# A change to a kernel

A Trainium2 kernel in Tile. Each change is traced through the code before it is run; then its result is given, and at the end why.

## The inputs

From the reference program:

~~~python
kernel_name = 'mk_sandwich_d1_jaxref_r2_a9e720'
_drawn_inputs = setup_inputs
def setup_inputs(seed: int=0):
    np.random.seed(seed)
    _w = jnp.asarray
    def _L0_attn_setup():
        import jax, jax.numpy as jnp
        import numpy as np
        H = 16
        W = 128
        NEG = -1000000000.0
        key = jax.random.key(seed)
        k1, k2 = jax.random.split(key)
        x = jax.random.normal(k1, (4, 2048, 512), dtype=jnp.float32)
        w_qkv = jax.random.normal(k2, (512, 1536), dtype=jnp.float32) * 0.02
        return {'x': x, 'w_qkv': w_qkv}
    _L0_attn_in = _L0_attn_setup()
    def _L0_ffn_setup():
        import jax, jax.numpy as jnp
        import numpy as np
        B, S, H, F, E = (8, 1024, 512, 2048, 8)
        INIT_LAMBDA = 0.2
        key = jax.random.key(seed)
        ks = jax.random.split(key, 12)
        std = 0.02
        return {'hidden_states': jax.random.normal(ks[0], (B, S, H), jnp.float32), 'gate_w1': jax.random.normal(ks[1], (H, H), jnp.float32) * 0.01, 'gate_b1': jnp.zeros((H,), jnp.float32), 'gate_w2': jax.random.normal(ks[2], (E, H), jnp.float32) * 0.01, 'gate_b2': jnp.full((E,), INIT_LAMBDA, jnp.float32), 'W1': jax.random.normal(ks[3], (F, H), jnp.float32) * std, 'b1': jax.random.normal(ks[4], (F,), jnp.float32) * std, 'W2': jax.random.normal(ks[5], (H, F), jnp.float32) * std, 'b2': jax.random.normal(ks[6], (H,), jnp.float32) * std, 'TW1': jax.random.normal(ks[7], (E, F, H), jnp.float32) * std, 'Tb1': jax.random.normal(ks[8], (E, F), jnp.float32) * std, 'TW2': jax.random.normal(ks[9], (E, H, F), jnp.float32) * std, 'Tb2': jax.random.normal(ks[10], (E, H), jnp.float32) * std}
    _L0_ffn_in = _L0_ffn_setup()
    _d = {'L0_attn_x': _L0_attn_in['x'], 'L0_attn_w_qkv': _L0_attn_in['w_qkv'], 'L0_ffn_gate_w1': _L0_ffn_in['gate_w1'], 'L0_ffn_gate_b1': _L0_ffn_in['gate_b1'], 'L0_ffn_gate_w2': _L0_ffn_in['gate_w2'], 'L0_ffn_gate_b2': _L0_ffn_in['gate_b2'], 'L0_ffn_W1': _L0_ffn_in['W1'], 'L0_ffn_b1': _L0_ffn_in['b1'], 'L0_ffn_W2': _L0_ffn_in['W2'], 'L0_ffn_b2': _L0_ffn_in['b2'], 'L0_ffn_TW1': _L0_ffn_in['TW1'], 'L0_ffn_Tb1': _L0_ffn_in['Tb1'], 'L0_ffn_TW2': _L0_ffn_in['TW2'], 'L0_ffn_Tb2': _L0_ffn_in['Tb2']}
    _x0 = _d['L0_attn_x']
    _d['L0_attn_x'] = jax.random.normal(jax.random.fold_in(jax.random.key(seed), 1), (4, 2048, 512), dtype=_x0.dtype)
    del _x0
    return _d
def setup_inputs(seed=0):
    import zlib
    import numpy as np
    out = dict(_drawn_inputs(seed))
    spreads = {'L0_ffn_gate_b1': (0.0, 0.737), 'L0_ffn_gate_b2': (0.20000000298023224, 0.2)}
    factors = {'L0_ffn_gate_w1': 3.548, 'L0_ffn_Tb1': 4.153, 'L0_ffn_Tb2': 2.72}
    for name, (base, spread) in spreads.items():
        noise = np.random.default_rng([zlib.crc32(name.encode()), seed]).standard_normal(out[name].shape)
        drawn = base * np.exp(spread * noise) if base else spread * noise
        out[name] = jnp.asarray(drawn.astype(out[name].dtype))
    for name, factor in factors.items():
        out[name] = (out[name] * factor).astype(out[name].dtype)
    return out
~~~

## The kernel

This version passes the check below. Parts that the changes do not touch are left out, as marked.

~~~python
from contextlib import ExitStack
import concourse.bass as bass
import concourse.tile as tile
from concourse import mybir
from concourse.bass import ts
from concourse.masks import make_identity
from concourse._compat import with_exitstack
F32 = mybir.dt.float32
AF = mybir.ActivationFunctionType
ALU = mybir.AluOpType
AX = mybir.AxisListType
PSUM = bass.MemoryType.PSUM
DRAM = bass.MemoryType.DRAM
P = 128
NB, L, D = 4, 2048, 512
H, E = 16, 32
W = 128
NW = L // W
KC = D // P
TB = 512
WB = TB // W
NBLK = L // TB
FF = 2048
NX = 8
FC = FF // P
HX = NX // 2
EPS = 1e-5
QSCALE = float(E) ** -0.5
@with_exitstack
def sandwich(ctx: ExitStack, tc: tile.TileContext, x, w_qkv, gw1, gb1, gw2, gb2, w1, b1, w2, b2, tw1, tb1, tw2, tb2, out):
    nc = tc.nc
    ctx.enter_context(tc.manual_schedule())
    const = ctx.enter_context(tc.tile_pool(name="const", bufs=1))
    small = ctx.enter_context(tc.tile_pool(name="small", bufs=4))
    mix = ctx.enter_context(tc.tile_pool(name="mix", bufs=2))
    wp = ctx.enter_context(tc.tile_pool(name="wp", bufs=1))
    dram = ctx.enter_context(tc.tile_pool(name="dram", bufs=1, space=DRAM))
    NBK = NB * NBLK
    NWA = NB * NW
    NS = NWA * KC
    HC = FC // 2
    Q = D // 2
    ident = const.tile([P, P], F32, name="ident")
    mhalf = const.tile([P, 1], F32, name="mhalf")
    g_all = [const.tile([P, NX], F32, name=f"g{b}") for b in range(NB)]
    mb1_all = [const.tile([P, FC], F32, name=f"mb1_{b}") for b in range(NB)]
    gw1_sb = const.tile([P, KC, D], F32, name="gw1_sb")
    gw2_sb = const.tile([P, KC, NX], F32, name="gw2_sb")
    gb1_sb = const.tile([P, KC], F32, name="gb1_sb")
    gb2_row = const.tile([P, NX], F32, name="gb2_row")
    gb2_col = const.tile([NX, 1], F32, name="gb2_col")
    b1_sb = const.tile([P, FC], F32, name="b1_sb")
    tb1_sb = const.tile([P, NX, FC], F32, name="tb1_sb")
    tb2_sb = const.tile([NX + 1, D], F32, name="tb2_sb")
    gcb = const.tile([NX + 1, P], F32, name="gcb")
    x1_d = {W_: dram.tile([P, D], F32, name=f"x1d_{W_}") for W_ in range(NWA)}
    xT_d = {K: dram.tile([P, KC, TB], F32, name=f"xTd_{K}") for K in range(NBK)}
    m1_d = {
        (b, c, i): dram.tile([P, 2, n, Q], F32, name=f"m1d_{b}_{c}_{i}")
# ... lines 60 to 63 left out
    m2_d = {b: dram.tile([P, 7, HC, Q], F32, name=f"m2d_{b}") for b in range(NB)}
    mb2_d = {b: dram.tile([P, D], F32, name=f"mb2d_{b}") for b in range(NB)}
    A11, A12, S1, S2, S4, S3, A22 = range(7)
    def stats(src, tag):
        st = small.tile([P, 6], F32, tag="st", name=f"st_{tag}")
        nc.vector.bn_stats(st, src)
        mv = small.tile([P, 2], F32, tag="mv", name=f"mv_{tag}")
        nc.vector.bn_aggr(mv, st)
        ve = small.tile([P, 1], F32, tag="ve", name=f"ve_{tag}")
        nc.gpsimd.tensor_scalar(ve, mv[:, 1:2], EPS, None, ALU.add)
        rs = small.tile([P, 1], F32, tag="rs", name=f"rs_{tag}")
        nc.gpsimd.tensor_tensor(rs, ve, mhalf, ALU.pow)
        return mv, rs
    def normalize(dst, src, sm):
        mv, rs = sm
        nc.vector.tensor_scalar(dst, src, mv[:, 0:1], rs, ALU.subtract, ALU.mult)
    def mixer():
# ... lines 81 to 83 left out
        def halves(t):
            return t.rearrange("(h c) p d -> c p h d", h=2)
        def load(n):
            b, s, c, e = todo[n]
            base, exps = ((w1, tw1), (w2, tw2))[s]
            if e == 0:
                acc = mix.tile([P, 2, D], F32, tag="acc", name=f"acc_{b}_{s}_{c}")
                nc.sync.dma_start(acc, halves(base)[c])
                accs[b, s, c] = acc
            et = mix.tile([P, 2, D], F32, tag="exps", bufs=4, name=f"exps_{b}_{s}_{c}_{e}")
            nc.sync.dma_start(et, halves(exps[e])[c])
            ets[n] = et
        def store(b, s, c, acc, sums):
            rows = acc.rearrange("p h (q d) -> p h q d", d=Q)
            if s == 0:
                early, later = (m1_d[b, c - c % 2, i][:, c % 2] for i in range(2))
                nc.sync.dma_start(early[:, A11 : A12 + 1, :], rows[:, 0])
                nc.sync.dma_start(early[:, S1 : S2 + 1, :], sums[:, 0:2, :])
                nc.sync.dma_start(later[:, S4 - 4, :], sums[:, 2, :])
                nc.sync.dma_start(later[:, S3 - 4 : A22 - 3, :], rows[:, 1])
            else:
                nc.sync.dma_start(m2_d[b][:, A11 : A12 + 1, c, :], rows[:, :, 0, :])
                nc.sync.dma_start(m2_d[b][:, S1 : S4 + 1, c, :], sums)
                nc.sync.dma_start(m2_d[b][:, S3 : A22 + 1, c, :], rows[:, :, 1, :])
# ... lines 108 to 110 left out
        for n, (b, s, c, e) in enumerate(todo):
# ... lines 112 to 119 left out
            if e == NX - 1:
# ... lines 121 to 123 left out
                sums = mix.tile([P, 3, Q], F32, tag="sums", bufs=1, name=f"sums_{b}_{s}_{c}")
# ... lines 125 to 132 left out
    def gate_matmuls(pm, xT, oc, kcs=range(KC)):
        for kc in kcs:
            nc.tensor.matmul(pm, lhsT=gw1_sb[:, kc, ts(oc, P)], rhs=xT[:, kc, :], start=(kc == 0), stop=(kc == KC - 1))
    def gate_sum(pm, K, oc, hsum, spare):
        hr = spare(f"hr_{K}_{oc}")
        k = 2 * (K % NBLK)
        nc.scalar.activation(hr, pm, AF.Relu, bias=gb1_sb[:, oc : oc + 1], accum_out=hsum[:, oc, k : k + 1])
    def gate_quarter_sum(K, row, col, src, dst):
        k = 2 * (K % NBLK) + col
        for f in range(2):
            oc = 2 * row + f
            nc.scalar.activation(
                dst[:, f, :],
                src[:, f, :],
                AF.Relu,
                bias=gb1_sb[:, oc : oc + 1],
                accum_out=hsum_of[K // NBLK][:, oc, k : k + 1],
            )
    def gate_half(pm, xT, ocs, kcs):
        for n, oc in enumerate(ocs):
            for kc in kcs[n]:
                nc.tensor.matmul(
                    pm[:, n * Q : (n + 1) * Q],
                    lhsT=gw1_sb[:, kc, ts(oc, P)],
                    rhs=xT[:, kc, :],
                    start=(n == kc == 0),
                    stop=True,
                    skip_group_check=True,
                )
    def gate_half_sum(pm, ocs, col, spare):
        hr = spare(f"hrl_{ocs[0]}_{col}")
        for n, oc in enumerate(ocs):
            part = slice(n * Q, (n + 1) * Q)
            nc.scalar.activation(
                hr[:, part],
                pm[:, part],
                AF.Relu,
                bias=gb1_sb[:, oc : oc + 1],
                accum_out=hsum_of[NB - 1][:, oc, col : col + 1],
            )
    def gate_end(b, hsum, bank, spare):
        hm = small.tile([P, KC], F32, tag="hm", name=f"hm_{b}")
        parts = small.tile([P, KC, NX], F32, tag="parts", bufs=1, name=f"parts_{b}")
        part = small.tile([P, NX], F32, tag="part", bufs=1, name=f"part_{b}")
        gc = small.tile([NX, 1], F32, tag="gc", name=f"gc_{b}")
        ones_of = []
        def means():
            ones_of.append(spare(f"ones_{b}")[:, :P])
            nc.gpsimd.memset(ones_of[0], 1.0)
            nc.vector.tensor_reduce(hm, hsum, AX.X, ALU.add)
            nc.vector.tensor_tensor(parts, gw2_sb, hm.unsqueeze(2).to_broadcast([P, KC, NX]), ALU.mult)
            nc.vector.tensor_reduce(part, parts.rearrange("p k e -> p e k"), AX.X, ALU.add)
        def experts():
            ones = ones_of[0]
            pg = bank(f"pg_{b}")
            nc.tensor.matmul(pg[:, :NX], lhsT=ones, rhs=part, start=True, stop=True)
            nc.tensor.matmul(pg[:NX, NX : NX + 1], lhsT=part, rhs=ones[:, :1], start=True, stop=True)
            nc.vector.scalar_tensor_tensor(gc, pg[:NX, NX : NX + 1], 1.0 / L, gb2_col, ALU.mult, ALU.add)
            nc.vector.scalar_tensor_tensor(g_all[b], pg[:, :NX], 1.0 / L, gb2_row, ALU.mult, ALU.add)
            nc.vector.tensor_copy(gcb[:NX, :], gc.to_broadcast([NX, P]))
        def first_biases():
            mb1 = mb1_all[b]
            weighted = spare(f"weighted_{b}")[:, : NX * FC].rearrange("p (e c) -> p e c", e=NX)
            nc.vector.tensor_tensor(weighted, tb1_sb, g_all[b].unsqueeze(2).to_broadcast([P, NX, FC]), ALU.mult)
            nc.vector.tensor_reduce(mb1, weighted.rearrange("p e c -> p c e"), AX.X, ALU.add)
            nc.vector.tensor_tensor(mb1, mb1, b1_sb, ALU.add)
        def second_biases():
            pb = bank(f"pb_{b}")
            nc.tensor.matmul(pb, lhsT=gcb, rhs=tb2_sb, start=True, stop=True)
            mb2 = spare(f"mb2s_{b}")
            nc.vector.tensor_copy(mb2, pb)
            nc.sync.dma_start(mb2_d[b], mb2)
        return means, experts, first_biases, second_biases
    win = {}
    oT_last = const.tile([P, KC, P], F32, name="oT_last")
    hsum_of = {
        b: const.tile([P, KC, 2 * NBLK], F32, name=f"hsum_{b}") for b in range(NB)
    }
    def out_transposes(W_, pt):
        for g in range(KC):
            nc.tensor.transpose(pt[:, g, :], win[W_]["oT"][:, g, :], ident)
    def out_scaled(W_, pt):
        st = win[W_]
        rden = small.tile([P, H], F32, tag="rden", name=f"rden_{W_}")
        nc.vector.reciprocal(rden, st["den"])
        a = st["a"]
        nc.vector.tensor_tensor(
            a.rearrange("p (h e) -> p h e", e=E),
            pt.rearrange("p g (r e) -> p (g r) e", e=E),
            rden.unsqueeze(2).to_broadcast([P, H, E]),
            ALU.mult,
        )
        st["sb"] = stats(a, f"b{W_}")
    def residual(W_):
        st = win[W_]
        x1 = st["x1"]
        normalize(x1, st["a"], st["sb"])
        nc.vector.tensor_tensor(x1, x1, st["x"], ALU.add)
        nc.sync.dma_start(x1_d[W_], x1)
        st["sc"] = stats(x1, f"c{W_}")
    def normed(W_):
        st = win[W_]
        normalize(st["xn2"], st["x1"], st["sc"])
    def xn2_transposes(W_, pt):
        for kc in range(KC):
            nc.tensor.transpose(pt[:, kc, :], win[W_]["xn2"][:, ts(kc, P)], ident)
    def xn2_store(W_, pt):
        K, w = divmod(W_, WB)
        xo = win[W_]["xo"]
        nc.scalar.copy(xo, pt)
        nc.sync.dma_start(xT_d[K][:, :, ts(w, P)], xo)
        del win[W_]
    xT_of, tT_of, w1_of = {}, {}, {}
    def load_block(K):
        xT_of[K] = wp.tile([P, KC, TB], F32, tag="w0", name=f"fxT_{K}")
        nc.sync.dma_start(xT_of[K], xT_d[K])
    def quarters(K):
        xT = xT_of[K]
        return [xT[:, 2 * i : 2 * i + 2, j * Q : (j + 1) * Q] for i in range(2) for j in range(2)]
    def right_sums(K):
        b11, b12, b21, b22 = quarters(K)
        t = tT_of[K] = wp.tile([P, 4, 2, Q], F32, tag="w1", name=f"tT_{K}")
        nc.vector.tensor_tensor(t[:, 0], b12, b11, ALU.subtract)
        nc.vector.tensor_tensor(t[:, 2], b22, b12, ALU.subtract)
        nc.vector.tensor_tensor(t[:, 1], b22, t[:, 0], ALU.subtract)
        nc.vector.tensor_tensor(t[:, 3], b21, t[:, 1], ALU.subtract)
    def load_first(b, c, i, pool, tag):
        w1_of[c, i] = pool.tile([P, 2, (4, 3)[i], Q], F32, tag=tag, name=f"w1_{c}_{i}_{b}")
        nc.sync.dma_start(w1_of[c, i], m1_d[b, c, i])
    def hidden(cc, K, pool):
        if cc in (0, HC):
            t = wp.tile([P, 3, 2, Q], F32, tag="s1" if cc == 0 else "s2", name=f"u{cc}_{K}")
            return t[:, :2].rearrange("p f h t -> p f (h t)")
        return pool.tile([P, 2, TB], F32, tag=f"u{cc}", name=f"u{cc}_{K}")
    us = {}
    blend = mixer()
    with ExitStack() as actx:
        qkvp = actx.enter_context(tc.tile_pool(name="qkvp", bufs=2))
        work = actx.enter_context(tc.tile_pool(name="work", bufs=2))
        ps_s = actx.enter_context(tc.tile_pool(name="ps_s", bufs=2, space=PSUM))
        ps_t = actx.enter_context(tc.tile_pool(name="ps_t", bufs=3, space=PSUM))
        ps_m = actx.enter_context(tc.tile_pool(name="ps_m", bufs=1, space=PSUM))
        def load_tile(K, t, tag, bufs):
            b, k = divmod(K, NBLK)
            xt = qkvp.tile([P, D], F32, tag=tag, bufs=bufs, name=f"{tag}_{K}_{t}")
            nc.sync.dma_start(xt, x[b, k * TB + t * P : k * TB + (t + 1) * P])
            return xt
# ... lines 280 to 282 left out
        wqkv = [wp.tile([P, KC, D], F32, tag=f"w{i}", name=f"wqkv_{i}") for i in range(3)]
# ... lines 284 to 289 left out
        def load_rest():
            nc.sync.dma_start(gw1_sb, gw1.rearrange("(k p) o -> p k o", p=P))
            nc.sync.dma_start(gw2_sb, gw2.rearrange("(k p) e -> p k e", p=P))
            nc.sync.dma_start(gb1_sb, gb1)
            nc.sync.dma_start(gb2_row, gb2.rearrange("e o -> o e").to_broadcast([P, NX]))
            nc.sync.dma_start(gb2_col, gb2)
            nc.sync.dma_start(b1_sb, b1)
            nc.sync.dma_start(tb1_sb, tb1)
            nc.sync.dma_start(tb2_sb[:NX, :], tb2)
            nc.sync.dma_start(tb2_sb[NX : NX + 1, :], b2)
        def norm_stats(K, t):
            xs_of[K, t] = stats(x_of[K, t], f"a{K}_{t}")
        def norm_tile(K, t):
            xn = xn_of[K, t] = x_of.pop((K, t))
            normalize(xn, xn, xs_of.pop((K, t)))
        def place_tile(K, t, evac, then=None):
            if t == 0:
                xnT_of[K] = qkvp.tile([P, KC, TB], F32, tag="xnT", bufs=2, name=f"xnT_{K}")
            pt = ps_t.tile([P, KC, P], F32, tag="pt", name=f"pt_a{K}_{t}")
            xn = xn_of.pop((K, t))
            for kc in range(KC):
                nc.tensor.transpose(pt[:, kc, :], xn[:, ts(kc, P)], ident)
            if then is None:
                evac(xnT_of[K][:, :, ts(t, P)], pt)
            else:
                then.append(lambda: evac(xnT_of[K][:, :, ts(t, P)], pt))
        def projection(K, i):
            if i == 0 and K % 2 == 0:
                return wp.tile([P, KC, TB], F32, tag="q0", name=f"q_{K}")
            return qkvp.tile([P, KC, TB], F32, tag="qkv"[i], bufs=2 if i else 1, name=f"{'qkv'[i]}_{K}")
        def left_factors(i):
            w = wqkv[i] if i < 3 else gw1_sb
            l11, l12, l21, l22 = (w[:, 2 * j : 2 * j + 2, h * Q : (h + 1) * Q] for h in range(2) for j in range(2))
            if i < 3:
                s = wp.tile([P, 3, 2, Q], F32, tag=("w3", "s1", "s2")[i], name=f"wsum_{i}")
            else:
                s = qkvp.tile([P, 3, 2, Q], F32, tag="gsum", bufs=1, name="gsum")
            nc.vector.tensor_tensor(s[:, 0], l21, l22, ALU.add)
            nc.vector.tensor_tensor(l21, l11, l21, ALU.subtract)
            nc.vector.tensor_tensor(s[:, 1], s[:, 0], l11, ALU.subtract)
            nc.vector.tensor_tensor(s[:, 2], l12, s[:, 1], ALU.subtract)
            lefts[i] = {"11": l11, "12": l12, "22": l22, "S1": s[:, 0], "S2": s[:, 1], "S3": l21, "S4": s[:, 2]}
        def right_factors(K, part, i=0):
            x = (gT_of if i == 3 else xnT_of)[K]
            K = (K, i == 3)
            r11, r12, r21, r22 = (x[:, 2 * i : 2 * i + 2, j * Q : (j + 1) * Q] for i in range(2) for j in range(2))
            if part == 0:
                t = wp.tile([P, 3, 2, Q], F32, tag="tx", name=f"tx_{K[0]}_{K[1]}")
# ... lines 338 to 345 left out
        PAIRS = 4 * (NWA - 5)
# ... lines 347 to 356 left out
        def paired(K, i, u, half):
            if u not in chain and half == 0:
                bank[1] = ps_t.tile([P, KC, P], F32, tag="pt", name=f"pm_{K}_{i}_{u}").rearrange(
                    "p (a b) t -> p a (b t)", a=2
                )
            elif u == 1 and half == 0:
                bank[0] = ps_m.tile([P, 2, Q], F32, tag="pm", name=f"pm_{K}_{i}_{u}")
# ... lines 364 to 379 left out
            def to(row, col):
                if i == 2:
                    row, col = col, row
                return d[K][:, 2 * row : 2 * row + 2, col * Q : (col + 1) * Q]
            def put(at, n):
                if i == 0:
                    nc.scalar.mul(to(*at), bank[n], QSCALE)
                else:
                    nc.scalar.copy(to(*at), bank[n])
            def add(at, n, other):
                if i == 0:
                    nc.vector.scalar_tensor_tensor(to(*at), bank[n], QSCALE, to(*other), ALU.mult, ALU.add)
                else:
                    nc.vector.tensor_tensor(to(*at), bank[n], to(*other), ALU.add)
# ... lines 394 to 407 left out
        def product(K, i, u, half, key=0):
            l, r, begins, _, _ = products[u]
            if begins and half == 0 and key:
                sc = ps_s.tile([P, 2, TB], F32, tag="sc", name=f"pm_{K}_{i}_{u}")
                bank[key] = sc[:, 0, :].rearrange("p (a b) -> p a b", a=2)
            elif begins and half == 0:
                bank[0] = ps_m.tile([P, 2, Q], F32, tag="pm", name=f"pm_{K}_{i}_{u}")
# ... lines 415 to 450 left out
        def span_of(W_):
            b, w = divmod(W_, NW)
            lo, hi = max(w - 1, 0), min(w + 1, NW - 1)
            return b * NW + lo, hi - lo + 1
        def open_window(W_):
            win[W_] = {
                "nm": small.tile([P, H], F32, tag="nm", name=f"nm_{W_}"),
                "den": small.tile([P, H], F32, tag="den", name=f"den_{W_}"),
# ... lines 459 to 464 left out
            win[W_] |= {
                **dict.fromkeys(("a", "x1", "xn2"), work.tile([P, D], F32, tag="x1", name=f"x1_{W_}")),
                "oT": work.tile([P, KC, P], F32, tag="oT", name=f"oT_{W_}"),
                "xo": work.tile([P, KC, P], F32, tag="xo", name=f"xo_{W_}"),
                "x": load_tile(W_ // WB, W_ % WB, "xr", 2),
            }
        def scores(i):
# ... lines 472 to 481 left out
            scs = [ps_s.tile([P, 2, TB], F32, tag="sc", name=f"sc_{i}_{u}") for u in range(2)]
# ... lines 483 to 498 left out
        def exponentials(i, heads):
# ... lines 500 to 503 left out
            for r in heads:
                h = g * 4 + r
                pr = work.tile([P, 3 * W], F32, tag="pr", bufs=4, name=f"pr_{i}_{r}")
# ... lines 507 to 514 left out
        def turn(i, j):
            W_, g = divmod(i, KC)
            st = win[W_]
            pt = ps_t.tile([P, 4, W], F32, tag="pt", name=f"ptp_{i}_{j}")
            for r in range(4):
                nc.tensor.transpose(pt[:, r, :], st["pr"][g * 4 + r][:, ts(j, W)], ident)
            prT = work.tile([P, 4, W], F32, tag="prT", bufs=6, name=f"prT_{i}_{j}")
            if j == 2 and 12 <= i < 16:
                nc.vector.tensor_copy(prT, pt)
            else:
                nc.scalar.copy(prT, pt)
            st["prT"][g, j] = prT
        def values(i, n):
# ... lines 528 to 530 left out
            if n == 0 or i == 0:
                bank["po"] = ps_t.tile([P, KC, P], F32, tag="pt", name=f"po_{i}")
# ... lines 533 to 551 left out
        slots = range(-16, NS + 64)
# ... lines 553 to 581 left out
        def spare(name):
            return work.tile([P, TB], F32, tag="hr", name=name)
        def spare_bank(name):
            return ps_t.tile([P, KC, P], F32, tag="pt", name=name).rearrange("p k t -> p (k t)")
        def load_gate(K):
            gT_of[K] = qkvp.tile([P, KC, TB], F32, tag="xnT", bufs=2, name=f"gT_{K}")
            nc.sync.dma_start(gT_of[K], xT_d[K])
        def gate_tile(K, oc, half):
            if half == 0:
                bank[0] = ps_m.tile([P, TB], F32, tag="pm", name=f"pmg_{K}_{oc}")
            gate_matmuls(bank[0], gT_of[K], oc, range(2 * half, 2 * half + 2))
# ... lines 593 to 646 left out
        def load_gate_half():
            gT_of[NBK - 1] = qkvp.tile([P, KC, Q], F32, tag="xnT", bufs=2, name="gT_half")
            nc.sync.dma_start(gT_of[NBK - 1], xT_d[NBK - 1][:, :, :Q])
        def gate_half_tile(ocs, half):
            if half == 0:
                bank[0] = ps_m.tile([P, TB], F32, tag="pm", name=f"pmgl_{ocs[0]}")
            gate_half(bank[0], gT_of[NBK - 1], ocs, (range(KC), ()) if half == 0 else ((), range(KC)))
# ... lines 654 to 660 left out
        def via_pt(fill, use, W_, tag, then=None):
            pt = ps_t.tile([P, KC, P], F32, tag="pt", name=f"{tag}_{W_}")
            fill(W_, pt)
            if then is None:
                use(W_, pt)
            else:
                then.append(lambda: use(W_, pt))
        for W_ in range(NWA - 1):
            i = 4 * W_ + (5 if 4 * W_ + 3 < PAIRS else 4)
            mid[i].insert(0, lambda W_=W_: via_pt(out_transposes, out_scaled, W_, "pto"))
            rest[i + 1].append(lambda W_=W_: residual(W_))
            rest[i + 2].append(lambda W_=W_: normed(W_))
            mid[i + 3].append(lambda W_=W_, a=aux[i + 3]: via_pt(xn2_transposes, xn2_store, W_, "ptx", a))
        first[232].append(lambda: load_block(0))
        first[232].append(lambda: load_first(0, 0, 1, wp, "w3"))
# ... lines 676 to 680 left out
        def restore():
            whole["21"] = spare("w1_21").rearrange("p (f d) -> p f d", f=2)
            nc.vector.tensor_tensor(whole["21"], w1_of[0, 0][:, :, A11], w1_of[0, 1][:, :, S3 - 4], ALU.subtract)
        def early(n, half):
            cc, f = HC * (n // 2), n % 2
            if half == 0:
                bank[0] = ps_m.tile([P, TB], F32, tag="pm", name=f"pme_{n}")
# ... lines 688 to 705 left out
        def restore_gate():
            nc.vector.tensor_tensor(lefts[3]["S3"], lefts[3]["11"], lefts[3]["S3"], ALU.subtract)
# ... lines 708 to 715 left out
        idle = ps_m.tile([P, P], F32, tag="pm", name="idle")
        def keep_busy(n):
            for _ in range(n):
                nc.tensor.matmul(idle, lhsT=ident, rhs=ident, start=True, stop=True)
        keep_busy(10)
        norm_stats(0, 0)
        def one(u, i):
            key = (1, 2, 0)[i]
            for half in range(2):
                product(0, i, u, half, key)
            produced(0, i, u, key)
        for t in range(WB):
# ... lines 728 to 759 left out
        MIXED = (1, 0, 1, 1, 2, 1, 1, 2, 2, 1, 1, 1, 2, 1, 2, 2)
# ... lines 761 to 799 left out
    with ExitStack() as fctx:
        wts = fctx.enter_context(tc.tile_pool(name="wts", bufs=1, reuse_waits="tile"))
        io = fctx.enter_context(tc.tile_pool(name="io", bufs=2, reuse_waits="tile"))
        ps_x = fctx.enter_context(tc.tile_pool(name="ps_x", bufs=2, space=PSUM, reuse_waits="tile"))
        ps_y = fctx.enter_context(tc.tile_pool(name="ps_y", bufs=1, space=PSUM, reuse_waits="tile"))
        x1s, t1s, w2s, mb2_of = {}, {}, {}, {}
        sets = [(K, c) for K in range(NBK) for c in range(0, HC, 2)]
        def home(c, i):
            return (wp, (("w2", "w3"), ("q0", "tx"))[c // 2][i]) if c < 4 else (wts, f"w1_{c}_{i}")
        def left(n, which):
            i, j = divmod(which, 4)
            return w1_of[sets[n][1], i][:, :, j]
        def product(bank, factor, right, start):
            for f in range(2):
                for kc in range(2):
                    nc.tensor.matmul(
                        bank[:, f, :],
                        lhsT=factor[:, f, kc * P : (kc + 1) * P],
                        rhs=right[:, kc, :],
                        start=(start and f == 0 and kc == 0),
                        stop=True,
                        skip_group_check=True,
                    )
        def gelu(K, c, u, half, src):
            for f in range(2):
                nc.scalar.activation(
                    u[:, f, half * Q : (half + 1) * Q],
                    src[:, f, :],
                    AF.Gelu_apprx_tanh,
                    bias=mb1_all[K // NBLK][:, c + f : c + f + 1],
                )
        def begin(n):
            K, c = sets[n]
            b11, b12, b21, b22 = quarters(K)
            for cc in (c, c + HC):
                us[cc] = hidden(cc, K, wts)
            S = {
                "u": us[c],
                "u_": us[c + HC],
                "X": ps_x.tile([P, 2, Q], F32, tag="x", name=f"px_{n}"),
                "Z": ps_x.tile([P, 2, Q], F32, tag="z", name=f"pz_{n}"),
            }
            S["Y"] = ps_y.tile([P, 2, Q], F32, tag="y", bufs=1, name=f"py_{n}")
            S["v"] = io.tile([P, 2, Q], F32, tag="cp", bufs=4, name=f"cpv_{n}")
            product(S["X"], left(n, A11), b11, True)
            if n == 1:
                Y = S["Y"].rearrange("p a b -> p (a b)")
                nc.tensor.matmul(Y, lhsT=ident, rhs=xT_of[K][:, 0, :], start=True, stop=True)
            nc.scalar.copy(S["Y"], S["X"])
            product(S["Z"], left(n, S1), tT_of[K][:, 0], True)
            nc.scalar.copy(S["v"], S["Z"])
            return S
        def middle(n, S, before, step):
            K, c = sets[n]
            b11, b12, b21, b22 = quarters(K)
            t, X, Z = tT_of[K], S["X"], S["Z"]
            product(S["Y"], left(n, A12), b21, False)
            step()
            product(X, left(n, S2), t[:, 1], False)
            S["b"] = io.tile([P, 2, Q], F32, tag="cp", bufs=4, name=f"cpb_{n}")
            nc.scalar.copy(S["b"], X)
            if before:
                end(*before)
            gelu(K, c, S["u"], 0, S["Y"])
            product(Z, left(n, S4), b22, False)
            step()
            nc.vector.tensor_tensor(S["b"], Z, S["b"], ALU.add)
            product(X, left(n, S3), t[:, 2], False)
            step()
            nc.vector.tensor_tensor(S["v"], X, S["v"], ALU.add)
            step()
        def end(n, S):
            K, c = sets[n]
            product(S["X"], left(n, A22), tT_of[K][:, 3], False)
            gelu(K, c, S["u"], 1, S["b"])
            gelu(K, c + HC, S["u_"], 1, S["v"])
            gelu(K, c + HC, S["u_"], 0, S["X"])
            more_sums(K, c)
        def more_sums(K, c):
            b12, b22 = us[c][:, :, Q:], us[c + HC][:, :, Q:]
            t1s[c] = wts.tile([P, 2, Q], F32, tag=f"t1_{c}", name=f"t1_{c}_{K}")
            nc.gpsimd.tensor_tensor(t1s[c], b12, us[c][:, :, :Q], ALU.subtract)
            nc.gpsimd.tensor_tensor(b12, b22, b12, ALU.subtract)
            b, k = divmod(K, NBLK)
            if k == NBLK - 1 and b + 1 < NB:
                for i in range(2):
                    load_first(b + 1, c, i, *home(c, i))
        order = [A11, S1, A12, S2, S4, S3, A22]
        def load_second(g):
            K, j = divmod(g, 7)
            if K < NBK:
                w2s[g] = wts.tile([P, HC, Q], F32, tag="w2s", bufs=3, name=f"w2s_{g}")
                nc.sync.dma_start(w2s[g], m2_d[K // NBLK][:, order[j]])
        def product2(K, j, bank, right, start, closing=None, tiles=range(2)):
            w = w2s[7 * K + j]
            for c in range(HC):
                if c == 2 and closing:
                    end(*closing)
                for t in tiles:
                    nc.tensor.matmul(
                        bank[:, t, :],
                        lhsT=right(c - c % 2)[:, c % 2, ts(t, P)],
                        rhs=w[:, c, :],
                        start=(start and c == 0 and t == tiles[0]),
                        stop=True,
                        skip_group_check=True,
                    )
            load_second(7 * K + j + 3)
        def bank2(tag, name):
            return ps_y.tile([P, 2, Q], F32, tag=tag, name=name)
        def second(K, closing, steps, load_x1):
            mb = mb2_of[K // NBLK]
            mlo, mhi = (mb[:, i * Q : (i + 1) * Q].unsqueeze(1).to_broadcast([P, 2, Q]) for i in range(2))
            y = {h: io.tile([P, 2, D], F32, tag=f"y{h}", bufs=1, name=f"y{h}_{K}") for h in range(2)}
            (c11, c21), (c12, c22) = ((y[h][:, :, :Q], y[h][:, :, Q:]) for h in range(2))
            add = lambda out, bank, other: nc.vector.tensor_tensor(out, bank, other, ALU.add)
            b11 = lambda c: us[c][:, :, :Q]
            t3 = lambda c: us[c][:, :, Q:]
            b21 = lambda c: us[c + HC][:, :, :Q]
            b22 = lambda c: us[c + HC][:, :, Q:]
            t1 = lambda c: t1s[c]
            X, Z, Y = bank2("x2", f"px2_{K}"), bank2("z2", f"pz2_{K}"), bank2("y2", f"py2_{K}")
            product2(K, 0, X, b11, True, closing)
            add(c11, X, mlo)
            steps()
            yield
            product2(K, 1, Z, t1, True)
            add(c22, Z, mhi)
            steps()
            yield
            product2(K, 2, Y, b21, True)
            for c in range(0, HC, 2):
                nc.gpsimd.tensor_tensor(t1s[c], b22(c), t1s[c], ALU.subtract)
            add(c11, Y, c11)
            steps()
            yield
            product2(K, 3, X, t1, False)
            for c in range(0, HC, 2):
                nc.gpsimd.tensor_tensor(b21(c), b21(c), t1s[c], ALU.subtract)
            add(c12, X, mlo)
            steps()
            yield
            product2(K, 4, Z, b22, False)
            add(c12, Z, c12)
            steps()
            load_x1(K, 2)
            load_x1(K, 3)
            if K + 1 == NBK:
                for t in range(2):
                    load_x1(K, t, "cp", 4)
            yield
            product2(K, 5, X, t3, False)
            add(c21, X, mhi)
            add(c22, X, c22)
            steps()
            yield
            Y = bank2("y2", f"py2b_{K}")
            if K + 1 < NBK:
                product2(K, 6, Y, b21, True)
                for t in range(2):
                    pending.append((K, t + 2, y[1][:, t, :], stats(y[1][:, t, :], f"d{K}_{t + 2}")))
                add(c21, Y, c21)
                steps()
                for t in range(2):
                    pending.append((K, t, y[0][:, t, :], stats(y[0][:, t, :], f"d{K}_{t}")))
                yield
                return
            Z = bank2("z2", f"pz2b_{K}")
            product2(K, 6, Y, b21, True, tiles=(0,))
            product2(K, 6, Z, b21, True, tiles=(1,))
            for t in range(2):
                standard(K, t + 2, y[1][:, t, :], stats(y[1][:, t, :], f"d{K}_{t + 2}"))
            halves = [small.tile([P, 2, 6], F32, tag="halves", bufs=2, name=f"halves_{t}") for t in range(2)]
            for t in range(2):
                nc.vector.bn_stats(halves[t][:, 0, :], c11[:, t])
            def summed(t, bank):
                nc.vector.tensor_tensor(c21[:, t], bank[:, t, :], c21[:, t], ALU.add)
                nc.vector.bn_stats(halves[t][:, 1, :], c21[:, t])
                mv = small.tile([P, 2], F32, tag="mv", name=f"mv_e{t}")
                nc.vector.bn_aggr(mv, halves[t])
                rs = small.tile([P, 1], F32, tag="rs", name=f"rs_e{t}")
                nc.gpsimd.tensor_scalar(rs, mv[:, 1:2], EPS, None, ALU.add)
                nc.gpsimd.tensor_tensor(rs, rs, mhalf, ALU.pow)
                return mv, rs
            sm = summed(0, Y)
            for t in range(2):
                finish(K, t + 2, y[1][:, t, :])
            normalize(y[0][:, 0, :], y[0][:, 0, :], sm)
            sm = summed(1, Z)
            finish(K, 0, y[0][:, 0, :])
            normalize(y[0][:, 1, :], y[0][:, 1, :], sm)
            finish(K, 1, y[0][:, 1, :])
            yield
        def load_x1(K, t, tag="x1", bufs=2):
            x1s[K, t] = io.tile([P, D], F32, tag=tag, bufs=bufs, name=f"fx1_{K}_{t}")
            nc.sync.dma_start(x1s[K, t], x1_d[K * WB + t])
        def standard(K, t, y, sm):
            mv, rs = sm
            shift = small.tile([P, 1], F32, tag="shift", name=f"shift_{K}_{t}")
            nc.gpsimd.tensor_scalar(shift, mv[:, 0:1], rs, -1.0, ALU.mult, ALU.mult)
            nc.scalar.activation(y, y, AF.Identity, bias=shift, scale=rs)
        def finish(K, t, y):
            b, k = divmod(K, NBLK)
            x1 = x1s.pop((K, t))
            nc.vector.tensor_tensor(x1, x1, y, ALU.add)
            nc.sync.dma_start(out[b, k * TB + t * P : k * TB + (t + 1) * P], x1)
        last = NWA - 1
        gT_last = []
        places = [io.tile([P, 2, D], F32, tag=f"y{h}", bufs=1, name=f"last_{h}") for h in range(2)]
        win[last] |= {
            "a": places[0][:, 0, :],
            "xo": places[0][:, 1, :].rearrange("p (k t) -> p k t", t=P),
            "x1": places[1][:, 0, :],
            "xn2": places[1][:, 1, :],
            "x": io.tile([P, D], F32, tag="x1", name="x_last"),
        }
        def in_bank(fill, use):
            pt = bank2("x2", f"pl_{use.__name__}").rearrange("p a (b t) -> p (a b) t", t=P)
            fill(last, pt)
            use(last, pt)
        def spare(name):
            return io.tile([P, 2, Q], F32, tag="cp", bufs=4, name=name).rearrange("p a b -> p (a b)")
        def spare_bank(name):
            return ps_x.tile([P, 2, Q], F32, tag="x", name=name).rearrange("p a b -> p (a b)")
        def load_gate_last():
            gT_last.append(wp.tile([P, KC, Q], F32, tag="w0", name="gT_last"))
            nc.sync.dma_start(gT_last[0], xT_d[NBK - 1][:, :, Q:])
        def gate_last(n):
            ocs = (2 * n, 2 * n + 1)
            pm = ps_x.tile([P, 2, Q], F32, tag="xz"[n], name=f"pmg_last_{n}").rearrange("p a b -> p (a b)")
            gate_half(pm, gT_last[0], ocs, (range(KC), range(KC)))
            gate_half_sum(pm, ocs, 2 * NBLK - 1, spare)
        means, experts, first_biases, second_biases = gate_end(NB - 1, hsum_of[NB - 1], spare_bank, spare)
        hooks = {
            ("set", 0): [lambda: in_bank(out_transposes, out_scaled)],
            ("set", 1): [lambda: residual(last)],
            ("set", 2): [lambda: normed(last)],
            ("set", 3): [lambda: in_bank(xn2_transposes, xn2_store)],
            ("product", 0, 0): [load_gate_last],
            ("product", 0, 2): [lambda: gate_last(0), lambda: gate_last(1)],
            ("product", 0, 4): [means],
            ("product", 0, 5): [experts, first_biases],
            ("product", 1, 0): [second_biases],
        }
        for c in range(0, HC, 2):
            for i in range(2):
                if c > 2:
                    load_first(0, c, i, *home(c, i))
        nc.sync.dma_start(win[last]["x"], x[NB - 1, L - P :])
        for g in range(3):
            load_second(g)
        pending, normed_y = [], []
        def mixing(*counts):
            counts = iter(counts)
            def steps():
                for _ in range(next(counts)):
                    next(blend, None)
            return steps
        for K in range(NBK):
            b, k = divmod(K, NBLK)
            if k == 0:
                mb2_of[b] = io.tile([P, D], F32, tag="mb2", bufs=1, name=f"mb2_{b}")
                nc.sync.dma_start(mb2_of[b], mb2_d[b])
            before = None
            for c in range(0, HC, 2):
                n = K * (HC // 2) + c // 2
                if n == 0:
                    for cc in (0, HC):
                        for f in range(2):
                            bias = mb1_all[0][:, cc + f : cc + f + 1]
                            nc.scalar.activation(us[cc][:, f, :], us[cc][:, f, :], AF.Gelu_apprx_tanh, bias=bias)
                    more_sums(0, 0)
                    for f in hooks[("set", 0)]:
                        f()
                    continue
                S = begin(n)
                if n < 2:
                    step = mixing(0, 0, 0, 0)
                elif K == 0 or (k == NBLK - 1 and b + 1 < NB):
                    step = mixing(0, 1, 0, 1)
                else:
                    step = mixing(*((2, 1, 1, 1) if c == 2 else (1, 1, 1, 1)))
                middle(n, S, before, step)
                before = (n, S)
                for p in normed_y:
                    finish(*p)
                for p in normed_y:
                    if p[1] >= 2:
                        load_x1(p[0], p[1] - 2)
                normed_y.clear()
                for p in pending[:2]:
                    standard(*p)
                    normed_y.append(p[:3])
                del pending[:2]
                for f in hooks.get(("set", n), ()):
                    f()
            for j, _ in enumerate(second(K, before, mixing(3, 2, 3, 2, 2, 3, 2), load_x1)):
                if j == (0 if K else 3) and K + 1 < NBK:
                    load_block(K + 1)
                if j == (2 if K else 5) and K + 1 < NBK:
                    right_sums(K + 1)
                for f in hooks.get(("product", K, j), ()):
                    f()
_INS = ["x", "w_qkv", "gw1", "gb1", "gw2", "gb2", "w1", "b1", "w2", "b2", "tw1", "tb1", "tw2", "tb2"]
def kernel(
    L0_attn_x,
    L0_attn_w_qkv,
    L0_ffn_gate_w1,
    L0_ffn_gate_b1,
    L0_ffn_gate_w2,
    L0_ffn_gate_b2,
    L0_ffn_W1,
    L0_ffn_b1,
    L0_ffn_W2,
    L0_ffn_b2,
    L0_ffn_TW1,
    L0_ffn_Tb1,
    L0_ffn_TW2,
    L0_ffn_Tb2,
):
    import numpy as np
    import concourse.bacc as bacc
    from concourse.bass_utils import run_bass_kernel_spmd
    a = np.asarray
    laid = {
        "x": a(L0_attn_x),
        "w_qkv": a(L0_attn_w_qkv),
        "gw1": a(L0_ffn_gate_w1).T,
        "gb1": a(L0_ffn_gate_b1).reshape(KC, P).T,
        "gw2": a(L0_ffn_gate_w2).T,
        "gb2": a(L0_ffn_gate_b2).reshape(NX, 1),
        "w1": a(L0_ffn_W1).reshape(FC, P, KC, P).transpose(0, 3, 2, 1).reshape(FC, P, D),
        "b1": a(L0_ffn_b1).reshape(FC, P).T,
        "w2": a(L0_ffn_W2).T.reshape(FC, P, D),
        "b2": a(L0_ffn_b2).reshape(1, D),
        "tw1": a(L0_ffn_TW1).reshape(NX, FC, P, KC, P).transpose(0, 1, 4, 3, 2).reshape(NX, FC, P, D),
        "tb1": a(L0_ffn_Tb1).reshape(NX, FC, P).transpose(2, 0, 1),
        "tw2": a(L0_ffn_TW2).transpose(0, 2, 1).reshape(NX, FC, P, D),
        "tb2": a(L0_ffn_Tb2),
    }
    nc = bacc.Bacc("TRN2", target_bir_lowering=False, num_devices=1)
    arrays, args = {}, []
    for name in _INS:
        arr = np.ascontiguousarray(laid[name])
        arrays[f"in_{name}"] = arr
        args.append(nc.dram_tensor(f"in_{name}", arr.shape, mybir.dt.from_np(arr.dtype), kind="ExternalInput").ap())
    args.append(nc.dram_tensor("out_0", (NB, L, D), F32, kind="ExternalOutput").ap())
    with tile.TileContext(nc) as tc:
        sandwich(tc, *args)
    r = run_bass_kernel_spmd(nc, [arrays], core_ids=[0])
    return r.results[0]["out_0"]
~~~

## The check

Each version is built for the chip and then run in the instruction-level simulator with its race detector on. The run must end, and the outputs must be finite and agree with the reference within bounds. A version can fail by a data race, a semaphore race, a deadlock, NaN or inf, wrong values, a read of memory that it has not written, or a refusal by the build. The simulator fills memory that was never written with NaN and refuses most reads of bytes that still belong to an earlier tile. Tile gives a tile its slot at its first write; tiles of one tag take their slots in the order in which the code first writes them, while other ready work may be reordered; a deadlock over slots is found when the kernel is built.

## Change 1, to the kernel above

~~~diff
--- before.py
+++ after.py
@@ -1031,11 +1031,10 @@
             gate_half_sum(pm, ocs, 2 * NBLK - 1, spare)
         means, experts, first_biases, second_biases = gate_end(NB - 1, hsum_of[NB - 1], spare_bank, spare)
         hooks = {
-            ("set", 0): [lambda: in_bank(out_transposes, out_scaled)],
-            ("set", 1): [lambda: residual(last)],
-            ("set", 2): [lambda: normed(last)],
-            ("set", 3): [lambda: in_bank(xn2_transposes, xn2_store)],
-            ("product", 0, 0): [load_gate_last],
+            ("set", 1): [lambda: in_bank(out_transposes, out_scaled)],
+            ("set", 2): [lambda: residual(last)],
+            ("set", 3): [lambda: normed(last)],
+            ("product", 0, 0): [lambda: in_bank(xn2_transposes, xn2_store), load_gate_last],
             ("product", 0, 2): [lambda: gate_last(0), lambda: gate_last(1)],
             ("product", 0, 4): [means],
             ("product", 0, 5): [experts, first_biases],
@@ -1069,8 +1068,6 @@
                             bias = mb1_all[0][:, cc + f : cc + f + 1]
                             nc.scalar.activation(us[cc][:, f, :], us[cc][:, f, :], AF.Gelu_apprx_tanh, bias=bias)
                     more_sums(0, 0)
-                    for f in hooks[("set", 0)]:
-                        f()
                     continue
                 S = begin(n)
                 if n < 2:
~~~

### Trace

1. Hunk 1 (`hooks`): the four stages of the last attention window each move one place later. `out_transposes/out_scaled` goes from set 0 to set 1, `residual` from 1 to 2, and `normed` from 2 to 3. `in_bank(xn2_transposes, xn2_store)` goes from set 3 to `("product", 0, 0)`, ahead of `load_gate_last`. Touched, among others: `ps_y` tag "x2" (one slot), `io` tags "y0" and "y1" (one slot each, through `places`), `small` stats tags, `xT_d[15]`, and `wp` tag "w0". Hunk 2 removes the loop in the `n == 0` branch that called `hooks[("set", 0)]`.

2. Does the removed loop leave a missing key? `("set", 0)` no longer exists, and its only unguarded lookup is gone with it. The remaining lookups use `hooks.get(..., ())`. Closed.

3. Trips of the set loop with K = 0: HC = 8, so c = 0, 2, 4, 6 gives n = 0, 1, 2, 3. n = 0 takes `continue`. n = 1 runs `begin`, `middle` and then the hook: `pl_out_scaled` takes "x2" and `out_scaled` writes `a = places[0][:, 0, :]`. n = 2 runs `residual`, which reads `a` and `x` and writes `places[1][:, 0, :]`. n = 3 runs `normed`, which writes `places[1][:, 1, :]`. Each stage reads what the previous set wrote, under the same `win[last]` names, so data reaches each reader in order.

4. Do the statistics survive one more set? `stats` tags in `small` have 4 slots. `pending` is empty during K = 0's sets, so `standard` makes no tiles there, and the printed mixer lines make none in `small`. `sb` and `sc` are each consumed one set later, as before. No problem appears here.

5. The moved `xn2` hook. `second(0, ...)` runs up to its first `yield` before hook `("product", 0, 0)`. That stretch contains `X, Z, Y = bank2("x2", f"px2_{K}"), ...`, `product2(K, 0, X, b11, True, closing)` and `add(c11, X, mlo)`. So `px2_0` gets its first write, and with it the single "x2" slot, before the hook. That can happen because `pl_out_scaled` was finished in set 1.

6. Question: may `pl_xn2_store` be written at that point? Its tag is "x2" in `ps_y`, opened with `bufs=1`, and `bank2` overrides nothing. `px2_0` is still in use: later come `product2(K, 3, X, t1, False)`, `add(c12, X, mlo)`, `product2(K, 5, X, t3, False)`, `add(c21, X, mhi)` and `add(c22, X, c22)`. The transposes therefore wait for accesses that the code issues afterwards. `tc.manual_schedule()` suggests the written order stands, which would block TensorE on its own later matmuls. A scheduler free to move ready work could perhaps run those matmuls first, so this alone might depend on reordering.

7. Second slot: `add(c11, X, mlo)` is the first write to `y0_0`, where `y[h]` is `tag=f"y{h}", bufs=1`. The earlier holder of "y0" is `last_0`, that is `places[0]`, first written by `out_scaled` in set 1. Its second half is `"xo": places[0][:, 1, :]`, written by `nc.scalar.copy(xo, pt)` in `xn2_store` and read by the store to `xT_d`. After the change both accesses come after `add(c11, ...)` in the code. `y0_0` thus cannot have its slot until `xn2_store` is done.

8. Following the cycle: `add(c11, X, mlo)` waits for release of `last_0`; that waits for `xn2_store`; that reads `pl_xn2_store`, whose transposes wait for release of `px2_0`; and that release waits for all accessors of `px2_0`, `add(c11, X, mlo)` among them. No reordering breaks this, since each link is a slot release or a data dependency. Before the change, `xn2_store` ran in set 3, ahead of all `second` writes, so neither slot was contended.

9. "y1" repeats the pattern: `xn2` is `places[1][:, 1, :]`, read by the moved transposes. The first write to `y1_0` is `add(c22, Z, mhi)` after the hook, so it queues behind the same block.

10. `load_gate_last`: it follows `xn2_store` in the same hook list, so its read of `xT_d[15]` keeps its order after the store. `load_block(1)` comes at j = 3, later on tag "w0". Neither is reached. The printed lines decide this; omitted parts of `mixer` and the attention phase do not bear on it.

11. Weighing: the cycle of steps 7 and 8 is certain on every schedule and is met while slots are assigned, before any wrong value or race could show. The forecast is a slot deadlock found when the kernel is built.

Verdict before the run: it deadlocks (chance of passing: 3 in 100).

### Result

The version deadlocked.

~~~text
DeadlockException: Deadlock detected!
Tile pl_xn2_store_21042 (needed by I-21043, InstMatmult from kernel.py::238) is waiting for a slot of tag 'x2' of pool 'ps_y' (bufs=1); all of that tag's slots are held by px2_0_20996.
Tile y0_0_20994 (needed by I-21030, InstTensorTensor from kernel.py::915) is waiting for a slot of tag 'y0' of pool 'io' (bufs=1); all of that tag's slots are held by last_0_20782.
Tile exps_1_1_2_1_21036 (needed by I-21037, InstDMACopy from kernel.py::94) is waiting for a slot of tag 'exps' of pool 'mix' (bufs=4); all of that tag's slots are held by exps_1_1_1_5_20922, exps_1_1_1_6_20981, exps_1_1_1_7_20990, exps_1_1_2_0_21033.
If the tiles on a line above must be live at the same time, raise bufs= for their tag or give some of them another tag.
  line 1144, in kernel: with tile.TileContext(nc) as tc:
~~~

## Trying a fix

Step 8 found this cycle. The message's pl_xn2_store waits for the one "x2" slot held by px2_0; y0_0 waits for the one "y0" slot held by last_0. The repair here finishes xn2_store before second(0, ...) first writes, so its hook returns to set 3, behind normed.

~~~diff
--- before.py
+++ after.py
@@ -1034,6 +1034,6 @@
             ("set", 1): [lambda: in_bank(out_transposes, out_scaled)],
             ("set", 2): [lambda: residual(last)],
-            ("set", 3): [lambda: normed(last)],
-            ("product", 0, 0): [lambda: in_bank(xn2_transposes, xn2_store), load_gate_last],
+            ("set", 3): [lambda: normed(last), lambda: in_bank(xn2_transposes, xn2_store)],
+            ("product", 0, 0): [load_gate_last],
             ("product", 0, 2): [lambda: gate_last(0), lambda: gate_last(1)],
             ("product", 0, 4): [means],
~~~

The set 3 hooks precede `px2_0` and `y0_0` in the code, and `pl_out_scaled` and `last_0` have all their accessors issued before those tiles need a slot. The first three stages stay one set later. `normed` and the transposes now share set 3, which adds only a data dependency and no tile. The "exps" line should clear once its engines move. The remaining risk is a left-out line that depends on the old timing, which looks small. Chance of passing: 93 in 100.

The patched version passed the check.

The run confirms that issuing the last stage in set 3 removes the deadlock; the patched version was not run on a chip. The patch cures the fault for the check. It gives up the one-place delay of `xn2_store` and the set between `normed` and the transposes; the other three delays stay. The set 3 hooks are the last code before the `second` loop for `K = 0`, so this is already the latest place ahead of that loop.

## Why change 1 failed

A tag with `bufs=1` gives its slot to a tile at the first write and frees it after the last access, so an access that the older tile still needs may not hang on the newer one. The rule comes from the message, the code and the check as described above. Before the change, the set 3 place of the last stage put all its accesses ahead of the first writes in `second`.

On a chip. The build stops while the instructions are being ordered, so no program exists and nothing reaches a chip.

The trace in hindsight. The forecast was right. Step 8 decided it, built on step 7 and on the slot count in step 6; these hold. The result does not settle step 6's doubt whether reordering could let the "x2" wait pass if it stood alone, because the "y0" link closes the cycle on any order. Step 9's "y1" queue is not named in the message; the patched version issues `xn2_transposes` before that write too. Step 4 leans on unseen mixer lines only for `small` tags, which did not matter. The trace did not foresee the `exps` line, which went away in the patched version.

To carry over. When a stage is moved past the first write of a tile that takes the last free slot of a tag the stage needs, list every tag that the stage's tiles hold or need. Then check whether any accessor of the new holder waits, directly or through other tiles, for a slot which that stage must free. With `bufs=1` every tile of the tag takes the last slot.
